# A change to a kernel

A Trainium2 kernel in raw Bass. Each change is traced through the code before it is run; then its result is given, and at the end why.

## The inputs

From the reference program:

~~~python
kernel_name = 'mk_seq_preln_d1_jaxref_r4_f01435'
_drawn_inputs = setup_inputs
def setup_inputs(seed: int=0):
    np.random.seed(seed)
    _w = jnp.asarray
    def _L0_attn_setup():
        import jax, jax.numpy as jnp
        import numpy as np
        BLOCK_H = 32
        BLOCK_W = 32
        N_FEAT = 1024
        K_FEAT = 1024
        key = jax.random.key(seed)
        k1, k2, k3 = jax.random.split(key, 3)
        data = jax.random.normal(k1, (4, 256, K_FEAT), dtype=jnp.float32)
        weight = jax.random.normal(k2, (N_FEAT, K_FEAT), dtype=jnp.float32) * 0.02
        nb, kb = (N_FEAT // BLOCK_H, K_FEAT // BLOCK_W)
        block_pattern = jax.random.randint(k3, (nb, kb), 0, 2, dtype=jnp.int32)
        mask = jnp.repeat(jnp.repeat(block_pattern, BLOCK_H, axis=0), BLOCK_W, axis=1)
        return {'data': data, 'weight': weight, 'mask': mask}
    _L0_attn_in = _L0_attn_setup()
    def _L0_ffn_setup():
        import jax, jax.numpy as jnp
        import numpy as np
        TOP_K = 2
        key = jax.random.key(seed)
        k0, k1, k2 = jax.random.split(key, 3)
        B, S, D, H, E = (4, 512, 1024, 1024, 8)
        sc = 1.0 / np.sqrt(D).astype(np.float32)
        x = jax.random.normal(k0, (B, S, D), dtype=jnp.float32)
        W_gate = jax.random.normal(k1, (D, E), dtype=jnp.float32) * sc
        b_gate = jnp.zeros((E,), dtype=jnp.float32)
        W_e = jax.random.normal(k2, (E, D, H), dtype=jnp.float32) * sc
        b_e = jnp.zeros((E, H), dtype=jnp.float32)
        return {'x': x, 'W_gate': W_gate, 'b_gate': b_gate, 'W_e': W_e, 'b_e': b_e}
    _L0_ffn_in = _L0_ffn_setup()
    _d = {'L0_attn_data': _L0_attn_in['data'], 'L0_attn_weight': _L0_attn_in['weight'], 'L0_attn_mask': _L0_attn_in['mask'], 'L0_ffn_W_gate': _L0_ffn_in['W_gate'], 'L0_ffn_b_gate': _L0_ffn_in['b_gate'], 'L0_ffn_W_e': _L0_ffn_in['W_e'], 'L0_ffn_b_e': _L0_ffn_in['b_e']}
    _x0 = _d['L0_attn_data']
    _d['L0_attn_data'] = jax.random.normal(jax.random.fold_in(jax.random.key(seed), 1), (4, 512, 1024), dtype=_x0.dtype)
    del _x0
    return _d
def setup_inputs(seed=0):
    import zlib
    import numpy as np
    out = dict(_drawn_inputs(seed))
    spreads = {'L0_ffn_b_gate': (0.0, 0.1), 'L0_ffn_b_e': (0.0, 0.1)}
    factors = {}
    for name, (base, spread) in spreads.items():
        noise = np.random.default_rng([zlib.crc32(name.encode()), seed]).standard_normal(out[name].shape)
        drawn = base * np.exp(spread * noise) if base else spread * noise
        out[name] = jnp.asarray(drawn.astype(out[name].dtype))
    for name, factor in factors.items():
        out[name] = (out[name] * factor).astype(out[name].dtype)
    return out
~~~

## The kernel

This version passes the check below. Parts that the changes do not touch are left out, as marked.

~~~python
from contextlib import ExitStack
import concourse.bass as bass
from concourse import mybir
F32 = mybir.dt.float32
F32R = mybir.dt.float32r
F16 = mybir.dt.float16
I32 = mybir.dt.int32
ALU = mybir.AluOpType
ACT = mybir.ActivationFunctionType
AX = mybir.AxisListType
P = 128
EPS = 1e-5
TOP_K = 2
HI, LO = 0, 1
GATHER, ADD = 0, 1
PASSES = [(HI, HI), (HI, LO), (LO, HI)]
def build(nc, data, weight, mask, w_gate, b_gate, w_e, b_e, out):
    N_TOK, D = data.shape
    N_EXP, _, H = w_e.shape
    KT = D // P
    NB = N_TOK // P
    HALF = 512
    NH = H // HALF
    NT = D // P
    SUB = 32
    NSUB = D // SUB
    JB = N_TOK // P
    NC = N_EXP * JB
    N_BLOCKS = (TOP_K * N_TOK + N_EXP * (P - 1)) // P
    assert D == 1024 and H == D and weight.shape == (D, D) and NC == P and N_EXP == 8
    HD = D // 2
    ctx = ExitStack()
    with ctx:
        x2_rows = nc.dram_tensor("x2_rows", (N_TOK, D), F32, kind="Internal").ap()
        cursor = [(nc.sbuf_base + 63) // 64 * 64]
        def at(name, shape, dt, offset):
            return nc.alloc_sbuf_tensor_at(name, shape, dt, offset=offset)
        def sb(name, shape, dt):
            size = 1
            for s in shape[1:]:
                size *= s
            size *= 2 if dt == F16 else 4
            t = at(name, shape, dt, cursor[0])
            cursor[0] += (size + 31) // 32 * 32
            return t
        slot_base = cursor[0]
        slots = sb("slots", [P, 2, 2, KT, H], F32R)
# ... lines 48 to 54 left out
        xr_offset = cursor[0]
        xr = sb("xr", [P, 2, D], F32)
        xT = sb("xT", [P, 2, 2, KT, P], F32R)
        x2 = sb("x2", [P, 2, D], F32)
        x2T = sb("x2T", [P, KT, P], F32)
        ident = sb("ident", [P, P], F32)
# ... lines 61 to 63 left out
        tri = sb("tri", [P, P], F16)
        ones16 = sb("ones16", [P, P], F16)
        lane = sb("lane", [P, P], F16)
        lane_first = sb("lane_first", [P, JB], F32)
        tri_e = sb("tri_e", [P, N_EXP, N_EXP], F32)
        upto = sb("upto", [P, N_EXP], F32)
        eminus = sb("eminus", [P, 2], F32)
        tok = sb("tok", [P, 1], F32)
        spare = sb("spare", [P, 1], F32)
# ... lines 73 to 83 left out
        st = sb("st", [P, 2, 2, 6], F32)
# ... lines 85 to 93 left out
        count = sb("count", [P, N_EXP], F32)
# ... lines 95 to 100 left out
        blk_tok = sb("blk_tok", [P, N_EXP, JB], F16)
        queue = sb("queue", [P, NC], F32)
        end, cursor[0] = cursor[0], xr_offset
        act_row = sb("act_row", [P, N_EXP, JB], F32)
        act_col = sb("act_col", [P, 2], F32)
        act_c16 = sb("act_c16", [P, 2], F16)
        queueT = sb("queueT", [P, P], F32)
        pick = sb("pick", [P, N_BLOCKS], F32)
        meta_in = sb("meta_in", [P, N_BLOCKS + N_EXP], F16)
        empty = sb("empty", [P, N_BLOCKS], F32)
        tok_of = sb("tok_of", [P, N_BLOCKS], I32)
        tok_at = sb("tok_at", [P, 2, 2], I32)
        e_of = sb("e_of", [P, N_BLOCKS], I32)
        slot_of = sb("slot_of", [P, N_BLOCKS], I32)
        ready_of = sb("ready_of", [P, N_BLOCKS], I32)
        through = sb("through", [P, N_EXP], I32)
        assert cursor[0] <= xr_offset + 2 * D * 4 and end <= nc.sbuf_usable_end
        def ps(name, shape, dt=F32):
            return ctx.enter_context(nc.psum_tensor(name, shape, dt))
        psT = ps("psT", [P, 2, KT, P])
        psO = ps("psO", [P, NH, HALF])
        psG = ps("psG", [P, HALF])
        psS = ps("psS", [P, HALF])
        psN = psS[:, 0:2 * N_EXP].rearrange("p (a e) -> p a e", e=N_EXP)
        psF = [psO[0:N_EXP, 1, :], psS[0:N_EXP, :]]
        psU = psG[:, 64:64 + KT * N_EXP]
        psW = psG[:, 256:256 + N_EXP]
        psL = psT[:, 1, KT // 2, 0:2 * N_EXP]
        psQ = psT[:, 1, 0, :]
        def sem(name):
            return ctx.enter_context(nc.semaphore(name))
        def even_odd(name):
            return [sem(name + "_even"), sem(name + "_odd")]
        s_const, s_vconst, s_small = sem("s_const"), sem("s_vconst"), sem("s_small")
        s_spare = sem("s_spare")
        s_w = [sem(f"s_w{r}") for r in range(NT)]
        s_m = [sem(f"s_m{r}") for r in range(NT)]
        l_x, l_xr, l_raw, l_raw0, l_bias = (even_odd(n) for n in ("l_x", "l_xr", "l_raw", "l_raw0", "l_bias"))
        l_x1, l_x2, l_gather, l_add = (even_odd(n) for n in ("l_x1", "l_x2", "l_gather", "l_add"))
        c_msum, c_em, c_wm, c_wlo = sem("c_msum"), sem("c_em"), sem("c_wm"), sem("c_wlo")
        c_group, c_wt, c_whi = sem("c_group"), sem("c_wt"), sem("c_whi")
        c_st1, c_ln1, c_t1, c_xhi, c_xlo = sem("c_st1"), sem("c_ln1"), sem("c_t1"), sem("c_xhi"), sem("c_xlo")
        c_mm, c_res, c_st2, c_ln2 = sem("c_mm"), sem("c_res"), sem("c_st2"), sem("c_ln2")
# ... lines 144 to 147 left out
        c_top, c_pos, c_hot, c_ids, c_queue = sem("c_top"), sem("c_pos"), sem("c_hot"), sem("c_ids"), sem("c_queue")
        c_tab_d, c_tab_p = sem("c_tab_d"), sem("c_tab_p")
        c_hi0, c_lo0, c_split = sem("c_hi0"), sem("c_lo0"), sem("c_split")
        c_turn, c_rhi, c_rlo, c_half = sem("c_turn"), sem("c_rhi"), sem("c_rlo"), sem("c_half")
        c_tok_g, c_tok_a = sem("c_tok_g"), sem("c_tok_a")
        c_out, c_seed = sem("c_out"), sem("c_seed")
        ST, TOP, HOT, RS1, RS2 = 3, 12, 8, 5, 4
        def w_half_of(r):
            return 1 if r == 0 else r % 2
        block = ctx.enter_context(nc.Block())
        NCONST = 19
        PASS_AT = NT // 2
        X1_AT = NT - 2
        @block.sync
        def _(eng):
            def load_x(t):
                if t >= 2:
                    eng.wait_ge(c_t1, t - 1)
                eng.dma_start(xb[:, t % 2, :], data[t * P:(t + 1) * P, :]).then_inc(l_x[t % 2], 16)
            for r in range(NT):
                rows = slice(r * P, (r + 1) * P)
                if r == 1:
                    load_x(0)
                if r == X1_AT - 1:
                    load_x(1)
                eng.dma_start(mask_stage[:, r, :], mask[rows, :]).then_inc(s_m[r], 16)
                eng.dma_start(w_stage[:, r, :], weight[rows, :]).then_inc(s_w[r], 16)
            eng.wait_ge(s_const, NCONST)
            eng.dma_start(out[N_TOK:N_TOK + P, :], raw[:, 0, :]).then_inc(s_spare, 16)
            eng.wait_ge(s_spare, 16)
            for i in range(-1, NB + 1):
                if 0 <= i < NB:
                    p = i % 2
                    if i >= 2:
                        eng.wait_ge(l_x1[p], 16 * (i // 2))
                        eng.wait_ge(c_ln2, i - 1)
                    eng.dma_start(xr[:, p, :], data[i * P:(i + 1) * P, :]).then_inc(l_xr[p], 16)
                if 0 <= i - 1:
                    p = (i - 1) % 2
                    eng.wait_ge(c_res, NH * i)
                    eng.dma_start(out[(i - 1) * P:i * P, :], xr[:, p, :]).then_inc(l_x1[p], 16)
                if 0 <= i < NB:
                    p, kt = i % 2, i // 2
                    if i >= 2:
                        eng.wait_ge(c_lo0, i - 1)
                    eng.dma_start(raw[:, p, 0:HALF], w_e[0, kt * P:(kt + 1) * P, p * HALF:(p + 1) * HALF]).then_inc(l_raw0[p], 16)
                if 2 <= i + 3 < NB:
                    load_x(i + 3)
                if 0 <= i - 1:
                    p = (i - 1) % 2
                    eng.wait_ge(c_ln2, i)
                    eng.dma_start(x2_rows[(i - 1) * P:i * P, :], x2[:, p, :]).then_inc(l_x2[p], 16)
            def load_bias(e):
                eng.dma_start(bias_slot[:, e % 2, :], b_e[e, :].partition_broadcast(P)).then_inc(l_bias[e % 2], 16)
            load_bias(0)
            eng.wait_ge(c_lo0, NB)
            for e in range(1, N_EXP):
                for kt in range(KT):
                    n = KT * (e - 1) + kt
                    if n >= 2:
                        eng.wait_ge(c_split, 2 * KT + 2 * (n - 1))
                    eng.dma_start(raw[:, kt % 2, :], w_e[e, kt * P:(kt + 1) * P, :]).then_inc(l_raw[kt % 2], 16)
                load_bias(e)
        @block.tensor
        def _(eng):
            def one_pass(i, psum, p, moving, seeded=False):
                a, b = PASSES[i]
                for kt in range(KT):
                    last = eng.matmul(psum, xT[:, p, a, kt, :], moving(b, kt), start=(i == 0 and kt == 0 and not seeded),
                                      stop=(i == len(PASSES) - 1 and kt == KT - 1), skip_group_check=seeded)
                return last
            def products(psum, p, moving, seeded=False):
                for i in range(len(PASSES)):
                    last = one_pass(i, psum, p, moving, seeded)
                return last
# ... lines 223 to 246 left out
            def w_half(n):
                return lambda part, kt: wT[:, part, kt, n * HALF:(n + 1) * HALF]
            def project_half(t, n):
                eng.wait_ge(c_xlo, t + 1)
                if t > 0:
                    eng.wait_ge(c_res, NH * (t - 1) + n + 1)
                products(psO[:, n, :], t % 2, w_half(n)).then_inc(c_mm, 1)
# ... lines 254 to 296 left out
            for i in range(-1, NB + 2):
# ... lines 298 to 309 left out
                if 0 <= i < NB:
# ... lines 311 to 314 left out
                    for part in (HI, LO):
                        for kt in range(KT):
                            last = eng.matmul(psG[0:4 * N_EXP, 0:P], gates[:, kt, :, :, :].rearrange("p a b e -> p (a b e)"),
                                              xT[:, i % 2, part, kt, :], start=(part == HI and kt == 0),
                                              stop=(part == LO and kt == KT - 1))
                    last.then_inc(c_gate, 1)
                if 0 <= i - 1 < NB:
                    t = i - 1
                    eng.wait_ge(c_top, TOP * t + 10)
                    if t > 0:
                        eng.wait_ge(c_hot, HOT * (t - 1) + 2)
                    eng.matmul(psN[:, 0, :], tri[:], chosen[:], start=True, stop=True)
                    eng.matmul(psN[:, 1, :], ones16[:], chosen[:], start=True, stop=True).then_inc(c_pos, 1)
                if 1 <= i < NB:
                    project_half(i, 1)
            eng.wait_ge(c_tab_d, 1)
            eng.matmul(psG[:, 0:1], act_row[:].rearrange("p e j -> p (e j)"), ident[:, 0:1], start=True, stop=True).then_inc(c_tab_p, 1)
            eng.wait_ge(c_queue, NB)
            eng.transpose(psT[:, 0, 0, :], queue[:], ident[:]).then_inc(c_tab_p, 1)
            eng.wait_ge(c_tab_d, 3)
            eng.matmul(psG[:, 16:17], tri[:], act_c16[:, 0:1], start=True, stop=True).then_inc(c_tab_p, 1)
            eng.wait_ge(c_tab_d, 8)
            eng.matmul(psG[:, 64:64 + N_BLOCKS], queueT[:], pick[:], start=True, stop=True).then_inc(c_half, NH)
            eng.matmul(psG[:, 128:128 + N_BLOCKS + N_EXP], ones16[:], meta_in[:], start=True, stop=True).then_inc(c_tab_p, 1)
            eng.wait_ge(c_tab_d, 14)
            eng.wait_ge(c_lo0, NB)
            for i in range(-1, N_BLOCKS):
                b = i + 1
                if b < N_BLOCKS:
                    eng.wait_ge(l_gather[b % 2], 16 * (b // 2 + 1))
                    if b >= 2:
                        eng.wait_ge(c_rhi, 2 * (b - 1))
                    if b == 2:
                        eng.wait_ge(c_rlo, 1)
                    for kt in range(KT):
                        last = eng.transpose(psT[:, b % 2, kt, :], x2[:, b % 2, kt * P:(kt + 1) * P], ident[:])
                    last.then_inc(c_turn, 1)
                b = i
                if b >= 0:
                    s = eng.value_load(slot_of[0:1, b:b + 1], min_val=0, max_val=1)
                    ready = eng.value_load(ready_of[0:1, b:b + 1], min_val=2 * KT, max_val=2 * KT * N_EXP)
                    eng.wait_ge(c_rlo, b + 1)
                    eng.wait_ge(c_split, ready)
                    for n in range(NH):
                        cols = slice(n * HALF, (n + 1) * HALF)
                        eng.wait_ge(c_seed, NH * b + n + 1)
                        moving = lambda part, kt: slots[:, bass.ds(s, 1), part, kt, cols].rearrange("p a n -> p (a n)")
                        products(psO[:, n, :], b % 2, moving, True).then_inc(c_half, 1)
        @block.scalar
        def _(eng):
            eng.dma_start(wg[:], w_gate.rearrange("(k p) e -> p k e", p=P)).then_inc(s_small, 16)
            eng.dma_start(bg[:], b_gate.partition_broadcast(P)).then_inc(s_small, 16)
            def x_hi(t):
                eng.wait_ge(c_t1, t + 1)
                if t >= 2:
                    eng.wait_ge(c_mm, NH * (t - 1))
                eng.activation(xT[:, t % 2, HI, :, :], psT[:, 0, :, :], ACT.Copy).then_inc(c_xhi, 1)
            def norm1(t):
                eng.wait_ge(c_rs1, RS1 * (t + 1))
# ... lines 374 to 417 left out
            def seed_half(b, slot, n):
# ... lines 419 to 421 left out
                eng.activation(psO[:, n, :], bias_slot[:, bass.ds(slot, 1), cols].rearrange("p a n -> p (a n)"),
                               ACT.Copy).then_inc(c_seed, 1)
            def biases_of(b):
                slot = eng.value_load(slot_of[0:1, b:b + 1], min_val=0, max_val=1)
                ready = eng.value_load(ready_of[0:1, b:b + 1], min_val=2 * KT, max_val=2 * KT * N_EXP)
                eng.wait_ge(c_split, ready)
                return slot
            eng.wait_ge(c_mm, NH * NB)
            eng.wait_ge(c_res, NH * NB)
            eng.wait_ge(c_tab_d, 14)
            eng.wait_ge(l_bias[0], 16)
            slot = biases_of(0)
            for n in range(NH):
# ... lines 435 to 450 left out
        def _(eng):
            eng.wait_ge(s_const, NCONST)
            eng.memset(count[:], 0.0).then_inc(s_vconst, 1)
            eng.memset(queue[:], 0.0).then_inc(s_vconst, 1)
            eng.tensor_reduce(eminus[:, 0:1], upto[:], AX.X, ALU.add).then_inc(s_vconst, 1)
            eng.wait_ge(s_vconst, 3)
            eng.tensor_scalar(eminus[:, 1:2], eminus[:, 0:1], -1.0, 1.0, ALU.mult, ALU.add).then_inc(s_vconst, 1)
            def stats1(t):
                eng.wait_ge(l_x[t % 2], 16 * (t // 2 + 1))
                if t >= 2:
                    eng.wait_ge(c_rs1, RS1 * (t - 1))
                    eng.wait_ge(c_ln1, t - 1)
                if t > 0:
                    eng.wait_ge(c_st1, ST * t)
                for g in range(2):
                    eng.bn_stats(st[:, 0, g, :], xb[:, t % 2, g * HD:(g + 1) * HD]).then_inc(c_st1, 1)
                eng.wait_ge(c_st1, ST * t + 2)
                eng.bn_aggr(mv[:, 0, t % 2, :], st[:, 0, :, :].rearrange("p g s -> p (g s)")).then_inc(c_st1, 1)
            def stats2(t):
                eng.wait_ge(c_res, NH * (t + 1))
                if t >= 2:
                    eng.wait_ge(c_rs2, RS2 * (t - 1))
                if t > 0:
                    eng.wait_ge(c_st2, ST * t)
                for g in range(2):
                    eng.bn_stats(st[:, 1, g, :], xr[:, t % 2, g * HD:(g + 1) * HD]).then_inc(c_st2, 1)
                eng.wait_ge(c_st2, ST * t + 2)
                eng.bn_aggr(mv[:, 1, t % 2, :], st[:, 1, :, :].rearrange("p g s -> p (g s)")).then_inc(c_st2, 1)
            def x_lo(t):
                eng.wait_ge(c_xhi, t + 1)
                eng.tensor_tensor(xT[:, t % 2, LO, :, :], psT[:, 0, :, :], xT[:, t % 2, HI, :, :].bitcast(F32),
                                  ALU.subtract).then_inc(c_xlo, 1)
            def residual(t, n):
                cols = slice(n * HALF, (n + 1) * HALF)
                if n == 0:
                    eng.wait_ge(l_xr[t % 2], 16 * (t // 2 + 1))
                eng.wait_ge(c_mm, NH * t + n + 1)
                eng.tensor_tensor(xr[:, t % 2, cols], xr[:, t % 2, cols], psO[:, n, :], ALU.add).then_inc(c_res, 1)
            def top2(t):
# ... lines 490 to 511 left out
                eng.wait_ge(c_top, base + 8)
                eng.tensor_reduce(rank[:], gt[:], AX.X, ALU.add).then_inc(c_top, 1)
                eng.wait_ge(c_top, base + 9)
                if t > 0:
                    eng.wait_ge(c_pos, t)
                if t >= 2:
                    eng.wait_ge(c_hot, HOT * (t - 1))
                eng.tensor_scalar(chosen[:], rank[:], float(TOP_K), None, ALU.is_lt).then_inc(c_top, 1)
                eng.tensor_scalar(chosen_tok[:, t % 2, :], rank[:], float(TOP_K), tok[:, 0:1], ALU.is_lt, ALU.mult).then_inc(c_top, 1)
                eng.wait_ge(c_top, base + 11)
                eng.tensor_scalar(tok[:], tok[:], float(P), None, ALU.add).then_inc(c_top, 1)
            def one_hots(t):
                base = HOT * t
                eng.wait_ge(c_pos, t + 1)
                if t > 0:
                    eng.wait_ge(c_hot, base)
                eng.tensor_tensor(pos[:], psN[:, 0, :], count[:], ALU.add).then_inc(c_hot, 1)
                eng.wait_ge(c_hot, base + 1)
                eng.tensor_tensor(count[:], count[:], psN[:, 1, :], ALU.add).then_inc(c_hot, 1)
                eng.tensor_copy(pos_i[:], pos[:]).then_inc(c_hot, 1)
                eng.wait_ge(c_hot, base + 3)
# ... lines 533 to 544 left out
            def add_queue(t):
                eng.wait_ge(c_ids, t + 1)
                if t > 0:
                    eng.wait_ge(c_queue, t)
                eng.tensor_tensor(queue[:], queue[:], psQ, ALU.add).then_inc(c_queue, 1)
            def split_chunk(e, kt):
                n = KT * (e - 1) + kt
                c = 2 * KT + 2 * n
                eng.wait_ge(l_raw[kt % 2], 16 * (n // 2 + 1))
                eng.tensor_copy(slots[:, e % 2, HI, kt, :], raw[:, kt % 2, :]).then_inc(c_split, 1)
                eng.wait_ge(c_split, c + 1)
                eng.tensor_tensor(slots[:, e % 2, LO, kt, :], raw[:, kt % 2, :],
                                  slots[:, e % 2, HI, kt, :].bitcast(F32), ALU.subtract).then_inc(c_split, 1)
# ... lines 558 to 596 left out
            eng.wait_ge(c_gw, 2)
            eng.tensor_tensor(gates[:, :, LO, 0, :], wg[:], gates[:, :, HI, 0, :].bitcast(F32), ALU.subtract).then_inc(c_gw, 1)
            eng.tensor_tensor(gates[:, :, LO, 1, :], folded, gates[:, :, HI, 1, :].bitcast(F32), ALU.subtract).then_inc(c_gw, 1)
            for i in range(0, NB + 1):
                if i >= 1:
                    residual(i - 1, 1)
                    stats2(i - 1)
                if i + 2 < NB:
                    stats1(i + 2)
                if i >= 1:
                    top2(i - 1)
                if i + 1 < NB:
                    x_lo(i + 1)
                if i < NB:
                    residual(i, 0)
                if 0 <= i - 2 < NB - 1:
                    add_queue(i - 2)
                if i >= 1:
                    one_hots(i - 1)
            eng.wait_ge(c_hot, HOT * (NB - 1) + 2)
            for p in range(2):
                eng.wait_ge(l_x1[p], 16 * (NB // 2))
            eng.wait_ge(c_ln2, NB)
            eng.tensor_tensor(act_row[:], count[:].unsqueeze(2).to_broadcast([P, N_EXP, JB]),
                              lane_first[:].unsqueeze(1).to_broadcast([P, N_EXP, JB]), ALU.is_gt).then_inc(c_tab_d, 1)
            add_queue(NB - 1)
            eng.wait_ge(c_tab_p, 1)
            eng.tensor_copy(act_col[:, 0:1], psG[:, 0:1]).then_inc(c_tab_d, 1)
            eng.tensor_copy(act_c16[:, 0:1], psG[:, 0:1]).then_inc(c_tab_d, 1)
            eng.wait_ge(c_tab_p, 2)
            eng.tensor_copy(queueT[:], psT[:, 0, 0, :]).then_inc(c_tab_d, 1)
            eng.wait_ge(c_tab_p, 3)
            eng.tensor_copy(act_col[:, 1:2], psG[:, 16:17]).then_inc(c_tab_d, 1)
            eng.wait_ge(c_tab_d, 5)
            eng.tensor_scalar(pick[:], lane[:, 0:N_BLOCKS], act_col[:, 1:2], act_col[:, 0:1], ALU.is_equal, ALU.mult).then_inc(c_tab_d, 1)
            eng.tensor_scalar(meta_in[:, N_BLOCKS:], upto[:], act_col[:, 0:1], None, ALU.mult).then_inc(c_tab_d, 1)
            eng.wait_ge(c_tab_d, 6)
            eng.tensor_scalar(meta_in[:, 0:N_BLOCKS], pick[:], eminus[:, 1:2], None, ALU.mult).then_inc(c_tab_d, 1)
            eng.wait_ge(c_tab_p, 4)
            eng.tensor_scalar(empty[:], psG[:, 64:64 + N_BLOCKS], 0.0, spare[:, 0:1], ALU.is_equal, ALU.mult).then_inc(c_tab_d, 1)
            eng.tensor_scalar(e_of[:], psG[:, 128:128 + N_BLOCKS], float(N_EXP - 1), None, ALU.add).then_inc(c_tab_d, 1)
            eng.tensor_scalar(through[:], psG[:, 128 + N_BLOCKS:128 + N_BLOCKS + N_EXP], float(NH), float(NH), ALU.mult, ALU.add).then_inc(c_tab_d, 1)
            eng.wait_ge(c_tab_d, 10)
            eng.scalar_tensor_tensor(tok_of[:], psG[:, 64:64 + N_BLOCKS], -1.0, empty[:], ALU.add, ALU.add).then_inc(c_tab_d, 1)
            eng.tensor_scalar(slot_of[:], e_of[:], 1, None, ALU.bitwise_and).then_inc(c_tab_d, 1)
            eng.tensor_scalar(ready_of[:], e_of[:], 1.0, float(2 * KT), ALU.add, ALU.mult).then_inc(c_tab_d, 1)
            eng.wait_ge(c_mm, NH * NB)
            for kt in range(2):
                split_chunk(1, kt)
            eng.wait_ge(c_rhi, 2)
            eng.tensor_tensor(xT[:, 0, LO, :, :], psT[:, 0, :, :], xT[:, 0, HI, :, :].bitcast(F32), ALU.subtract).then_inc(c_rlo, 1)
            for kt in range(2, KT):
                if kt == KT - 1:
                    eng.wait_ge(l_bias[1], 16)
                split_chunk(1, kt)
            eng.wait_ge(c_tab_d, 14)
            for e in range(2, N_EXP):
                used = eng.value_load(through[0:1, e - 2:e - 1], min_val=NH, max_val=NH * (N_BLOCKS + 1))
                eng.wait_ge(c_half, used)
                for kt in range(KT):
                    if kt == KT - 1:
# ... lines 658 to 660 left out
        def _(eng):
            eng.memset(ident[:], 0.0).then_inc(s_const, 1)
            eng.memset(group[:], 1.0).then_inc(s_const, 1)
            eng.memset(tri[:], 1.0).then_inc(s_const, 1)
            eng.memset(ones16[:], 1.0).then_inc(s_const, 1)
            eng.memset(ones[:], 1.0).then_inc(s_const, 1)
            eng.memset(tri_e[:], 1.0).then_inc(s_const, 1)
            eng.memset(upto[:], 1.0).then_inc(s_const, 1)
            eng.memset(raw[:, 0, :], 0.0).then_inc(s_const, 1)
            eng.memset(half_neg[:], -0.5).then_inc(s_const, 1)
            eng.memset(rs[:], 0.0).then_inc(c_split, 2 * KT)
            eng.iota(lane[:], [[1, P]], base=0, channel_multiplier=0, allow_small_or_imprecise_dtypes=True).then_inc(s_const, 1)
            eng.iota(lane_first[:], [[P, JB]], base=0, channel_multiplier=0, allow_small_or_imprecise_dtypes=True).then_inc(s_const, 1)
            eng.iota(tok[:], [[0, 1]], base=1, channel_multiplier=1, allow_small_or_imprecise_dtypes=True).then_inc(s_const, 1)
            eng.wait_ge(s_const, 12)
            eng.iota(spare[:], [[0, 1]], base=N_TOK + 1, channel_multiplier=1, allow_small_or_imprecise_dtypes=True).then_inc(s_const, 1)
            eng.affine_select(out=ident[:], in_=ident[:], pattern=[[-1, P]], compare_op=ALU.not_equal, fill=1.0,
                              base=0, channel_multiplier=1).then_inc(s_const, 1)
            g4 = group[:].rearrange("p (g s) -> p g s", s=SUB)
            eng.affine_select(out=g4, in_=g4, pattern=[[-SUB, P // SUB], [0, SUB]], compare_op=ALU.is_ge, fill=0.0,
                              base=0, channel_multiplier=1).then_inc(s_const, 1)
            eng.affine_select(out=tri[:], in_=tri[:], pattern=[[1, P]], compare_op=ALU.is_ge, fill=0.0,
                              base=-1, channel_multiplier=-1).then_inc(s_const, 1)
            eng.affine_select(out=tri_e[:], in_=tri_e[:], pattern=[[1, N_EXP], [-1, N_EXP]], compare_op=ALU.is_ge,
                              fill=0.0, base=-1, channel_multiplier=0).then_inc(s_const, 1)
            eng.affine_select(out=upto[:], in_=upto[:], pattern=[[JB, N_EXP]], compare_op=ALU.is_ge, fill=0.0,
                              base=JB - 1, channel_multiplier=-1).then_inc(s_const, 1)
            eng.wait_ge(s_const, 18)
            eng.affine_select(out=g4, in_=g4, pattern=[[SUB, P // SUB], [0, SUB]], compare_op=ALU.is_ge, fill=0.0,
                              base=SUB - 1, channel_multiplier=-1).then_inc(s_const, 1)
            def inverse_std1(t):
                if t > 0:
                    eng.wait_ge(c_rs1, RS1 * t)
                    eng.wait_ge(c_ln1, t)
                eng.wait_ge(c_st1, ST * (t + 1))
                mean, var = mv[:, 0, t % 2, 0:1], mv[:, 0, t % 2, 1:2]
                std2, inverse, shift = (rs[:, 0, i:i + 1] for i in range(3))
                eng.tensor_scalar(std2, var, EPS, None, ALU.add).then_inc(c_rs1, 1)
                eng.tensor_copy(kept[:, t, 1:2], mean).then_inc(c_rs1, 1)
                eng.wait_ge(c_rs1, RS1 * t + 1)
                eng.tensor_tensor(inverse, std2, half_neg[:], ALU.pow).then_inc(c_rs1, 1)
                eng.wait_ge(c_rs1, RS1 * t + 3)
                eng.tensor_scalar(shift, mean, inverse, -1.0, ALU.mult, ALU.mult).then_inc(c_rs1, 1)
                eng.tensor_tensor(kept[:, t, 0:1], std2, inverse, ALU.mult).then_inc(c_rs1, 1)
# ... lines 705 to 727 left out
            for i in range(0, NB + 1):
# ... lines 729 to 732 left out
                if i < NB:
                    kt, cols = i // 2, slice(i % 2 * HALF, (i % 2 + 1) * HALF)
                    eng.wait_ge(c_hi0, i + 1)
                    eng.tensor_tensor(slots[:, 0, LO, kt, cols], raw[:, i % 2, 0:HALF],
                                      slots[:, 0, HI, kt, cols].bitcast(F32), ALU.subtract).then_inc(c_lo0, 1)
            def gather_rows(b):
                if b >= 2:
                    eng.wait_ge(c_turn, b - 1)
                eng.tensor_copy(tok_at[:, GATHER, b % 2:b % 2 + 1], tok_of[:, b:b + 1]).then_inc(c_tok_g, 1)
                eng.wait_ge(c_tok_g, b + 1)
                eng.indirect_dma_start(x2[:, b % 2, :], None, x2_rows,
                                       bass.IndirectOffsetOnAxis(ap=tok_at[:, GATHER, b % 2:b % 2 + 1], axis=0),
                                       bounds_check=N_TOK - 1, oob_is_err=False).then_inc(l_gather[b % 2], 16)
            for p in range(2):
                eng.wait_ge(l_x1[p], 16 * (NB // 2))
                eng.wait_ge(l_x2[p], 16 * (NB // 2))
            eng.wait_ge(s_spare, 16)
            eng.wait_ge(c_tab_d, 12)
            for b in range(2):
                gather_rows(b)
            for b in range(N_BLOCKS):
                if b + 2 < N_BLOCKS:
                    gather_rows(b + 2)
                if b + 1 < N_BLOCKS:
                    eng.wait_ge(c_rhi, 2 * (b + 2))
                    p = (b + 1) % 2
                    eng.tensor_tensor(xT[:, p, LO, :, :], x2T[:], xT[:, p, HI, :, :].bitcast(F32), ALU.subtract).then_inc(c_rlo, 1)
                if b > 0:
                    eng.wait_ge(l_add[(b - 1) % 2], 16 * ((b - 1) // 2 + 1))
                eng.tensor_copy(tok_at[:, ADD, b % 2:b % 2 + 1], tok_of[:, b:b + 1]).then_inc(c_tok_a, 1)
                eng.wait_ge(c_tok_a, b + 1)
                eng.wait_ge(c_out, NH * (b + 1))
                eng.indirect_dma_start(out, bass.IndirectOffsetOnAxis(ap=tok_at[:, ADD, b % 2:b % 2 + 1], axis=0),
                                       xb[:, b % 2, :], None, bounds_check=N_TOK + P - 1,
                                       compute_op=ALU.add).then_inc(l_add[b % 2], 16)
            for p in range(2):
                eng.wait_ge(l_add[p], 16 * ((N_BLOCKS - 1 - p) // 2 + 1))
_INS = ["L0_attn_data", "L0_attn_weight", "L0_attn_mask", "L0_ffn_W_gate", "L0_ffn_b_gate", "L0_ffn_W_e", "L0_ffn_b_e"]
def kernel(**inputs):
    import numpy as np
    import concourse.bacc as bacc
    from concourse.bass_utils import run_bass_kernel_spmd
    nc = bacc.Bacc("TRN2", target_bir_lowering=False, num_devices=1)
    B, S, D = inputs["L0_attn_data"].shape
    arrays, args = {}, []
    for name in _INS:
        a = np.ascontiguousarray(inputs[name])
        if name == "L0_attn_data":
            a = a.reshape(B * S, D)
        arrays[name] = a
        args.append(nc.dram_tensor(name, a.shape, mybir.dt.from_np(a.dtype), kind="ExternalInput").ap())
    args.append(nc.dram_tensor("rows_out", (B * S + P, D), F32, kind="ExternalOutput").ap())
    build(nc, *args)
    r = run_bass_kernel_spmd(nc, [arrays], core_ids=[0])
    return r.results[0]["rows_out"][:B * S].reshape(B, S, D)
~~~

## The check

Each version is built for the chip and then run in the instruction-level simulator with its race detector on. The run must end, and the outputs must be finite and agree with the reference within bounds. A version can fail by a data race, a semaphore race, a deadlock, NaN or inf, wrong values, a read of memory that it has not written, or a refusal by the build. The simulator fills memory that was never written with NaN and refuses most reads of bytes that still belong to an earlier tile.

## Change 1, to the kernel above

~~~diff
--- before.py
+++ after.py
@@ -12,7 +12,6 @@
 EPS = 1e-5
 TOP_K = 2
 HI, LO = 0, 1
-GATHER, ADD = 0, 1
 PASSES = [(HI, HI), (HI, LO), (LO, HI)]
 def build(nc, data, weight, mask, w_gate, b_gate, w_e, b_e, out):
     N_TOK, D = data.shape
@@ -64,7 +63,8 @@
         tri = sb("tri", [P, P], F16)
         ones16 = sb("ones16", [P, P], F16)
         lane = sb("lane", [P, P], F16)
-        lane_first = sb("lane_first", [P, JB], F32)
+        own = sb("own", [P, N_EXP], F32)
+        first_col = sb("first_col", [P, 1], F32)
         tri_e = sb("tri_e", [P, N_EXP, N_EXP], F32)
         upto = sb("upto", [P, N_EXP], F32)
         eminus = sb("eminus", [P, 2], F32)
@@ -101,7 +101,8 @@
         blk_tok = sb("blk_tok", [P, N_EXP, JB], F16)
         queue = sb("queue", [P, NC], F32)
         end, cursor[0] = cursor[0], xr_offset
-        act_row = sb("act_row", [P, N_EXP, JB], F32)
+        own_count = sb("own_count", [P, N_EXP], F32)
+        count_col = sb("count_col", [P, 1], F32)
         act_col = sb("act_col", [P, 2], F32)
         act_c16 = sb("act_c16", [P, 2], F16)
         queueT = sb("queueT", [P, P], F32)
@@ -109,12 +110,14 @@
         meta_in = sb("meta_in", [P, N_BLOCKS + N_EXP], F16)
         empty = sb("empty", [P, N_BLOCKS], F32)
         tok_of = sb("tok_of", [P, N_BLOCKS], I32)
-        tok_at = sb("tok_at", [P, 2, 2], I32)
         e_of = sb("e_of", [P, N_BLOCKS], I32)
         slot_of = sb("slot_of", [P, N_BLOCKS], I32)
         ready_of = sb("ready_of", [P, N_BLOCKS], I32)
         through = sb("through", [P, N_EXP], I32)
-        assert cursor[0] <= xr_offset + 2 * D * 4 and end <= nc.sbuf_usable_end
+        x2_third = at("x2_third", [P, D], F32, xr_offset + D * 4)
+        assert cursor[0] <= xr_offset + D * 4 and end <= nc.sbuf_usable_end
+        def rows_of(b, cols=slice(0, D)):
+            return x2_third[:, cols] if b % 3 == 2 else x2[:, b % 3, cols]
         def ps(name, shape, dt=F32):
             return ctx.enter_context(nc.psum_tensor(name, shape, dt))
         psT = ps("psT", [P, 2, KT, P])
@@ -136,7 +139,8 @@
         s_w = [sem(f"s_w{r}") for r in range(NT)]
         s_m = [sem(f"s_m{r}") for r in range(NT)]
         l_x, l_xr, l_raw, l_raw0, l_bias = (even_odd(n) for n in ("l_x", "l_xr", "l_raw", "l_raw0", "l_bias"))
-        l_x1, l_x2, l_gather, l_add = (even_odd(n) for n in ("l_x1", "l_x2", "l_gather", "l_add"))
+        l_x1, l_x2, l_add = (even_odd(n) for n in ("l_x1", "l_x2", "l_add"))
+        l_gather = [sem(f"l_gather{i}") for i in range(3)]
         c_msum, c_em, c_wm, c_wlo = sem("c_msum"), sem("c_em"), sem("c_wm"), sem("c_wlo")
         c_group, c_wt, c_whi = sem("c_group"), sem("c_wt"), sem("c_whi")
         c_st1, c_ln1, c_t1, c_xhi, c_xlo = sem("c_st1"), sem("c_ln1"), sem("c_t1"), sem("c_xhi"), sem("c_xlo")
@@ -149,13 +153,12 @@
         c_tab_d, c_tab_p = sem("c_tab_d"), sem("c_tab_p")
         c_hi0, c_lo0, c_split = sem("c_hi0"), sem("c_lo0"), sem("c_split")
         c_turn, c_rhi, c_rlo, c_half = sem("c_turn"), sem("c_rhi"), sem("c_rlo"), sem("c_half")
-        c_tok_g, c_tok_a = sem("c_tok_g"), sem("c_tok_a")
         c_out, c_seed = sem("c_out"), sem("c_seed")
         ST, TOP, HOT, RS1, RS2 = 3, 12, 8, 5, 4
         def w_half_of(r):
             return 1 if r == 0 else r % 2
         block = ctx.enter_context(nc.Block())
-        NCONST = 19
+        NCONST = 21
         PASS_AT = NT // 2
         X1_AT = NT - 2
         @block.sync
@@ -208,6 +211,8 @@
                         eng.wait_ge(c_split, 2 * KT + 2 * (n - 1))
                     eng.dma_start(raw[:, kt % 2, :], w_e[e, kt * P:(kt + 1) * P, :]).then_inc(l_raw[kt % 2], 16)
                 load_bias(e)
+            for p in range(2):
+                eng.wait_ge(l_add[p], 16 * ((N_BLOCKS - 1 - p) // 2 + 1))
         @block.tensor
         def _(eng):
             def one_pass(i, psum, p, moving, seeded=False):
@@ -327,39 +332,41 @@
                     eng.matmul(psN[:, 1, :], ones16[:], chosen[:], start=True, stop=True).then_inc(c_pos, 1)
                 if 1 <= i < NB:
                     project_half(i, 1)
-            eng.wait_ge(c_tab_d, 1)
-            eng.matmul(psG[:, 0:1], act_row[:].rearrange("p e j -> p (e j)"), ident[:, 0:1], start=True, stop=True).then_inc(c_tab_p, 1)
+            eng.wait_ge(c_tab_d, 4)
+            eng.matmul(psG[:, 16:17], tri[:], act_c16[:, 0:1], start=True, stop=True).then_inc(c_tab_p, 1)
             eng.wait_ge(c_queue, NB)
             eng.transpose(psT[:, 0, 0, :], queue[:], ident[:]).then_inc(c_tab_p, 1)
-            eng.wait_ge(c_tab_d, 3)
-            eng.matmul(psG[:, 16:17], tri[:], act_c16[:, 0:1], start=True, stop=True).then_inc(c_tab_p, 1)
-            eng.wait_ge(c_tab_d, 8)
-            eng.matmul(psG[:, 64:64 + N_BLOCKS], queueT[:], pick[:], start=True, stop=True).then_inc(c_half, NH)
+            eng.wait_ge(c_tab_d, 7)
+            eng.matmul(psG[:, 64:64 + N_BLOCKS], queueT[:], pick[:], start=True, stop=True).then_inc(c_tab_p, 1)
+            eng.wait_ge(c_tab_d, 9)
             eng.matmul(psG[:, 128:128 + N_BLOCKS + N_EXP], ones16[:], meta_in[:], start=True, stop=True).then_inc(c_tab_p, 1)
-            eng.wait_ge(c_tab_d, 14)
+            eng.sem_inc(c_half, NH)
+            def transpose_rows(b):
+                eng.wait_ge(l_gather[b % 3], 16 * (b // 3 + 1))
+                if b >= 2:
+                    eng.wait_ge(c_rhi, 2 * (b - 1))
+                if b == 2:
+                    eng.wait_ge(c_rlo, 1)
+                for kt in range(KT):
+                    last = eng.transpose(psT[:, b % 2, kt, :], rows_of(b, slice(kt * P, (kt + 1) * P)), ident[:])
+                last.then_inc(c_turn, 1)
             eng.wait_ge(c_lo0, NB)
-            for i in range(-1, N_BLOCKS):
-                b = i + 1
-                if b < N_BLOCKS:
-                    eng.wait_ge(l_gather[b % 2], 16 * (b // 2 + 1))
-                    if b >= 2:
-                        eng.wait_ge(c_rhi, 2 * (b - 1))
-                    if b == 2:
-                        eng.wait_ge(c_rlo, 1)
-                    for kt in range(KT):
-                        last = eng.transpose(psT[:, b % 2, kt, :], x2[:, b % 2, kt * P:(kt + 1) * P], ident[:])
-                    last.then_inc(c_turn, 1)
-                b = i
-                if b >= 0:
-                    s = eng.value_load(slot_of[0:1, b:b + 1], min_val=0, max_val=1)
-                    ready = eng.value_load(ready_of[0:1, b:b + 1], min_val=2 * KT, max_val=2 * KT * N_EXP)
-                    eng.wait_ge(c_rlo, b + 1)
-                    eng.wait_ge(c_split, ready)
-                    for n in range(NH):
-                        cols = slice(n * HALF, (n + 1) * HALF)
-                        eng.wait_ge(c_seed, NH * b + n + 1)
-                        moving = lambda part, kt: slots[:, bass.ds(s, 1), part, kt, cols].rearrange("p a n -> p (a n)")
-                        products(psO[:, n, :], b % 2, moving, True).then_inc(c_half, 1)
+            transpose_rows(0)
+            eng.wait_ge(c_tab_d, 15)
+            for b in range(N_BLOCKS):
+                if 1 <= b and b + 1 < N_BLOCKS:
+                    transpose_rows(b + 1)
+                s = eng.value_load(slot_of[0:1, b:b + 1], min_val=0, max_val=1)
+                ready = eng.value_load(ready_of[0:1, b:b + 1], min_val=2 * KT, max_val=2 * KT * N_EXP)
+                eng.wait_ge(c_rlo, b + 1)
+                eng.wait_ge(c_split, ready)
+                for n in range(NH):
+                    cols = slice(n * HALF, (n + 1) * HALF)
+                    eng.wait_ge(c_seed, NH * b + n + 1)
+                    moving = lambda part, kt: slots[:, bass.ds(s, 1), part, kt, cols].rearrange("p a n -> p (a n)")
+                    products(psO[:, n, :], b % 2, moving, True).then_inc(c_half, 1)
+                    if b == 0 and n == 0:
+                        transpose_rows(1)
         @block.scalar
         def _(eng):
             eng.dma_start(wg[:], w_gate.rearrange("(k p) e -> p k e", p=P)).then_inc(s_small, 16)
@@ -428,7 +435,7 @@
                 return slot
             eng.wait_ge(c_mm, NH * NB)
             eng.wait_ge(c_res, NH * NB)
-            eng.wait_ge(c_tab_d, 14)
+            eng.wait_ge(c_tab_d, 15)
             eng.wait_ge(l_bias[0], 16)
             slot = biases_of(0)
             for n in range(NH):
@@ -455,6 +462,9 @@
             eng.tensor_reduce(eminus[:, 0:1], upto[:], AX.X, ALU.add).then_inc(s_vconst, 1)
             eng.wait_ge(s_vconst, 3)
             eng.tensor_scalar(eminus[:, 1:2], eminus[:, 0:1], -1.0, 1.0, ALU.mult, ALU.add).then_inc(s_vconst, 1)
+            eng.tensor_scalar(first_col[:], eminus[:, 0:1], float(P * JB), float(-P * JB * N_EXP), ALU.mult, ALU.add).then_inc(s_vconst, 1)
+            eng.wait_ge(s_vconst, 5)
+            eng.scalar_tensor_tensor(first_col[:], spare[:], float(P), first_col[:], ALU.mult, ALU.add).then_inc(s_vconst, 1)
             def stats1(t):
                 eng.wait_ge(l_x[t % 2], 16 * (t // 2 + 1))
                 if t >= 2:
@@ -466,14 +476,14 @@
                     eng.bn_stats(st[:, 0, g, :], xb[:, t % 2, g * HD:(g + 1) * HD]).then_inc(c_st1, 1)
                 eng.wait_ge(c_st1, ST * t + 2)
                 eng.bn_aggr(mv[:, 0, t % 2, :], st[:, 0, :, :].rearrange("p g s -> p (g s)")).then_inc(c_st1, 1)
+            def stats2_half(t, n):
+                eng.wait_ge(c_res, NH * t + n + 1)
+                if n == 0 and t > 0:
+                    eng.wait_ge(c_st2, ST * t)
+                eng.bn_stats(st[:, 1, n, :], xr[:, t % 2, n * HD:(n + 1) * HD]).then_inc(c_st2, 1)
             def stats2(t):
-                eng.wait_ge(c_res, NH * (t + 1))
                 if t >= 2:
                     eng.wait_ge(c_rs2, RS2 * (t - 1))
-                if t > 0:
-                    eng.wait_ge(c_st2, ST * t)
-                for g in range(2):
-                    eng.bn_stats(st[:, 1, g, :], xr[:, t % 2, g * HD:(g + 1) * HD]).then_inc(c_st2, 1)
                 eng.wait_ge(c_st2, ST * t + 2)
                 eng.bn_aggr(mv[:, 1, t % 2, :], st[:, 1, :, :].rearrange("p g s -> p (g s)")).then_inc(c_st2, 1)
             def x_lo(t):
@@ -519,7 +529,7 @@
                 eng.tensor_scalar(chosen[:], rank[:], float(TOP_K), None, ALU.is_lt).then_inc(c_top, 1)
                 eng.tensor_scalar(chosen_tok[:, t % 2, :], rank[:], float(TOP_K), tok[:, 0:1], ALU.is_lt, ALU.mult).then_inc(c_top, 1)
                 eng.wait_ge(c_top, base + 11)
-                eng.tensor_scalar(tok[:], tok[:], float(P), None, ALU.add).then_inc(c_top, 1)
+                eng.tensor_scalar(tok[:], tok[:], float(-P), None, ALU.add).then_inc(c_top, 1)
             def one_hots(t):
                 base = HOT * t
                 eng.wait_ge(c_pos, t + 1)
@@ -600,6 +610,7 @@
             for i in range(0, NB + 1):
                 if i >= 1:
                     residual(i - 1, 1)
+                    stats2_half(i - 1, 1)
                     stats2(i - 1)
                 if i + 2 < NB:
                     stats1(i + 2)
@@ -609,6 +620,7 @@
                     x_lo(i + 1)
                 if i < NB:
                     residual(i, 0)
+                    stats2_half(i, 0)
                 if 0 <= i - 2 < NB - 1:
                     add_queue(i - 2)
                 if i >= 1:
@@ -617,27 +629,30 @@
             for p in range(2):
                 eng.wait_ge(l_x1[p], 16 * (NB // 2))
             eng.wait_ge(c_ln2, NB)
-            eng.tensor_tensor(act_row[:], count[:].unsqueeze(2).to_broadcast([P, N_EXP, JB]),
-                              lane_first[:].unsqueeze(1).to_broadcast([P, N_EXP, JB]), ALU.is_gt).then_inc(c_tab_d, 1)
+            eng.tensor_tensor(own_count[:], count[:], own[:], ALU.mult).then_inc(c_tab_d, 1)
+            eng.wait_ge(c_tab_d, 1)
+            eng.tensor_reduce(count_col[:], own_count[:], AX.X, ALU.add).then_inc(c_tab_d, 1)
+            eng.wait_ge(c_tab_d, 2)
+            eng.tensor_scalar(act_col[:, 0:1], count_col[:], first_col[:, 0:1], None, ALU.is_gt).then_inc(c_tab_d, 1)
+            eng.tensor_scalar(act_c16[:, 0:1], count_col[:], first_col[:, 0:1], None, ALU.is_gt).then_inc(c_tab_d, 1)
             add_queue(NB - 1)
             eng.wait_ge(c_tab_p, 1)
-            eng.tensor_copy(act_col[:, 0:1], psG[:, 0:1]).then_inc(c_tab_d, 1)
-            eng.tensor_copy(act_c16[:, 0:1], psG[:, 0:1]).then_inc(c_tab_d, 1)
-            eng.wait_ge(c_tab_p, 2)
-            eng.tensor_copy(queueT[:], psT[:, 0, 0, :]).then_inc(c_tab_d, 1)
-            eng.wait_ge(c_tab_p, 3)
             eng.tensor_copy(act_col[:, 1:2], psG[:, 16:17]).then_inc(c_tab_d, 1)
             eng.wait_ge(c_tab_d, 5)
             eng.tensor_scalar(pick[:], lane[:, 0:N_BLOCKS], act_col[:, 1:2], act_col[:, 0:1], ALU.is_equal, ALU.mult).then_inc(c_tab_d, 1)
+            eng.wait_ge(c_tab_p, 2)
+            eng.tensor_copy(queueT[:], psT[:, 0, 0, :]).then_inc(c_tab_d, 1)
             eng.tensor_scalar(meta_in[:, N_BLOCKS:], upto[:], act_col[:, 0:1], None, ALU.mult).then_inc(c_tab_d, 1)
             eng.wait_ge(c_tab_d, 6)
             eng.tensor_scalar(meta_in[:, 0:N_BLOCKS], pick[:], eminus[:, 1:2], None, ALU.mult).then_inc(c_tab_d, 1)
+            eng.wait_ge(c_tab_p, 3)
+            eng.tensor_scalar(empty[:], psG[:, 64:64 + N_BLOCKS], 0.0, spare[:, 0:1], ALU.is_equal, ALU.mult).then_inc(c_tab_d, 1)
+            eng.wait_ge(c_tab_d, 10)
+            eng.scalar_tensor_tensor(tok_of[:], empty[:], float(N_TOK), psG[:, 64:64 + N_BLOCKS], ALU.add, ALU.subtract).then_inc(c_tab_d, 1)
             eng.wait_ge(c_tab_p, 4)
-            eng.tensor_scalar(empty[:], psG[:, 64:64 + N_BLOCKS], 0.0, spare[:, 0:1], ALU.is_equal, ALU.mult).then_inc(c_tab_d, 1)
             eng.tensor_scalar(e_of[:], psG[:, 128:128 + N_BLOCKS], float(N_EXP - 1), None, ALU.add).then_inc(c_tab_d, 1)
             eng.tensor_scalar(through[:], psG[:, 128 + N_BLOCKS:128 + N_BLOCKS + N_EXP], float(NH), float(NH), ALU.mult, ALU.add).then_inc(c_tab_d, 1)
-            eng.wait_ge(c_tab_d, 10)
-            eng.scalar_tensor_tensor(tok_of[:], psG[:, 64:64 + N_BLOCKS], -1.0, empty[:], ALU.add, ALU.add).then_inc(c_tab_d, 1)
+            eng.wait_ge(c_tab_d, 12)
             eng.tensor_scalar(slot_of[:], e_of[:], 1, None, ALU.bitwise_and).then_inc(c_tab_d, 1)
             eng.tensor_scalar(ready_of[:], e_of[:], 1.0, float(2 * KT), ALU.add, ALU.mult).then_inc(c_tab_d, 1)
             eng.wait_ge(c_mm, NH * NB)
@@ -649,7 +664,7 @@
                 if kt == KT - 1:
                     eng.wait_ge(l_bias[1], 16)
                 split_chunk(1, kt)
-            eng.wait_ge(c_tab_d, 14)
+            eng.wait_ge(c_tab_d, 15)
             for e in range(2, N_EXP):
                 used = eng.value_load(through[0:1, e - 2:e - 1], min_val=NH, max_val=NH * (N_BLOCKS + 1))
                 eng.wait_ge(c_half, used)
@@ -666,14 +681,14 @@
             eng.memset(ones[:], 1.0).then_inc(s_const, 1)
             eng.memset(tri_e[:], 1.0).then_inc(s_const, 1)
             eng.memset(upto[:], 1.0).then_inc(s_const, 1)
+            eng.memset(own[:], 1.0).then_inc(s_const, 1)
             eng.memset(raw[:, 0, :], 0.0).then_inc(s_const, 1)
             eng.memset(half_neg[:], -0.5).then_inc(s_const, 1)
             eng.memset(rs[:], 0.0).then_inc(c_split, 2 * KT)
             eng.iota(lane[:], [[1, P]], base=0, channel_multiplier=0, allow_small_or_imprecise_dtypes=True).then_inc(s_const, 1)
-            eng.iota(lane_first[:], [[P, JB]], base=0, channel_multiplier=0, allow_small_or_imprecise_dtypes=True).then_inc(s_const, 1)
-            eng.iota(tok[:], [[0, 1]], base=1, channel_multiplier=1, allow_small_or_imprecise_dtypes=True).then_inc(s_const, 1)
+            eng.iota(tok[:], [[0, 1]], base=N_TOK, channel_multiplier=-1, allow_small_or_imprecise_dtypes=True).then_inc(s_const, 1)
             eng.wait_ge(s_const, 12)
-            eng.iota(spare[:], [[0, 1]], base=N_TOK + 1, channel_multiplier=1, allow_small_or_imprecise_dtypes=True).then_inc(s_const, 1)
+            eng.iota(spare[:], [[0, 1]], base=0, channel_multiplier=1, allow_small_or_imprecise_dtypes=True).then_inc(s_const, 1)
             eng.affine_select(out=ident[:], in_=ident[:], pattern=[[-1, P]], compare_op=ALU.not_equal, fill=1.0,
                               base=0, channel_multiplier=1).then_inc(s_const, 1)
             g4 = group[:].rearrange("p (g s) -> p g s", s=SUB)
@@ -685,7 +700,11 @@
                               fill=0.0, base=-1, channel_multiplier=0).then_inc(s_const, 1)
             eng.affine_select(out=upto[:], in_=upto[:], pattern=[[JB, N_EXP]], compare_op=ALU.is_ge, fill=0.0,
                               base=JB - 1, channel_multiplier=-1).then_inc(s_const, 1)
-            eng.wait_ge(s_const, 18)
+            eng.affine_select(out=own[:], in_=own[:], pattern=[[-JB, N_EXP]], compare_op=ALU.is_ge, fill=0.0,
+                              base=0, channel_multiplier=1).then_inc(s_const, 1)
+            eng.wait_ge(s_const, 19)
+            eng.affine_select(out=own[:], in_=own[:], pattern=[[JB, N_EXP]], compare_op=ALU.is_ge, fill=0.0,
+                              base=JB - 1, channel_multiplier=-1).then_inc(s_const, 1)
             eng.affine_select(out=g4, in_=g4, pattern=[[SUB, P // SUB], [0, SUB]], compare_op=ALU.is_ge, fill=0.0,
                               base=SUB - 1, channel_multiplier=-1).then_inc(s_const, 1)
             def inverse_std1(t):
@@ -736,37 +755,31 @@
                     eng.tensor_tensor(slots[:, 0, LO, kt, cols], raw[:, i % 2, 0:HALF],
                                       slots[:, 0, HI, kt, cols].bitcast(F32), ALU.subtract).then_inc(c_lo0, 1)
             def gather_rows(b):
-                if b >= 2:
-                    eng.wait_ge(c_turn, b - 1)
-                eng.tensor_copy(tok_at[:, GATHER, b % 2:b % 2 + 1], tok_of[:, b:b + 1]).then_inc(c_tok_g, 1)
-                eng.wait_ge(c_tok_g, b + 1)
-                eng.indirect_dma_start(x2[:, b % 2, :], None, x2_rows,
-                                       bass.IndirectOffsetOnAxis(ap=tok_at[:, GATHER, b % 2:b % 2 + 1], axis=0),
-                                       bounds_check=N_TOK - 1, oob_is_err=False).then_inc(l_gather[b % 2], 16)
+                if b >= 3:
+                    eng.wait_ge(c_turn, b - 2)
+                eng.indirect_dma_start(rows_of(b), None, x2_rows,
+                                       bass.IndirectOffsetOnAxis(ap=tok_of[:, b:b + 1], axis=0),
+                                       bounds_check=N_TOK - 1, oob_is_err=False).then_inc(l_gather[b % 3], 16)
             for p in range(2):
                 eng.wait_ge(l_x1[p], 16 * (NB // 2))
                 eng.wait_ge(l_x2[p], 16 * (NB // 2))
             eng.wait_ge(s_spare, 16)
-            eng.wait_ge(c_tab_d, 12)
-            for b in range(2):
+            eng.wait_ge(c_tab_d, 11)
+            for b in range(3):
                 gather_rows(b)
             for b in range(N_BLOCKS):
-                if b + 2 < N_BLOCKS:
-                    gather_rows(b + 2)
                 if b + 1 < N_BLOCKS:
                     eng.wait_ge(c_rhi, 2 * (b + 2))
                     p = (b + 1) % 2
                     eng.tensor_tensor(xT[:, p, LO, :, :], x2T[:], xT[:, p, HI, :, :].bitcast(F32), ALU.subtract).then_inc(c_rlo, 1)
+                if b + 3 < N_BLOCKS:
+                    gather_rows(b + 3)
                 if b > 0:
                     eng.wait_ge(l_add[(b - 1) % 2], 16 * ((b - 1) // 2 + 1))
-                eng.tensor_copy(tok_at[:, ADD, b % 2:b % 2 + 1], tok_of[:, b:b + 1]).then_inc(c_tok_a, 1)
-                eng.wait_ge(c_tok_a, b + 1)
                 eng.wait_ge(c_out, NH * (b + 1))
-                eng.indirect_dma_start(out, bass.IndirectOffsetOnAxis(ap=tok_at[:, ADD, b % 2:b % 2 + 1], axis=0),
+                eng.indirect_dma_start(out, bass.IndirectOffsetOnAxis(ap=tok_of[:, b:b + 1], axis=0),
                                        xb[:, b % 2, :], None, bounds_check=N_TOK + P - 1,
                                        compute_op=ALU.add).then_inc(l_add[b % 2], 16)
-            for p in range(2):
-                eng.wait_ge(l_add[p], 16 * ((N_BLOCKS - 1 - p) // 2 + 1))
 _INS = ["L0_attn_data", "L0_attn_weight", "L0_attn_mask", "L0_ffn_W_gate", "L0_ffn_b_gate", "L0_ffn_W_e", "L0_ffn_b_e"]
 def kernel(**inputs):
     import numpy as np
~~~

### Trace

1. The diff, in order.
- Constants: `GATHER, ADD`, `lane_first`, `act_row`, `tok_at`, `c_tok_g` and `c_tok_a` go. `own`, `first_col`, `own_count`, `count_col` and `x2_third` (over `xr[:, 1]`) come. `l_gather` becomes three semaphores, and `NCONST` becomes 21.
- Sync: final `l_add` waits added.
- Tensor: the `act_row` matmul goes; the table matmuls get new waits (4, 7, 9) and counts; `sem_inc(c_half, NH)` is separate; `transpose_rows(1)` moves between block 0's halves.
- Scalar: 14 becomes 15.
- Vector: `first_col` computed, `stats2_half` split off, `tok` counts down, table section reordered with 15 increments.
- Pool: `own` built, `tok` and `spare` rebased, gathers three deep and reading `tok_of` directly.

2. Does `s_const` reach 21? Ten memsets on it (ident, group, tri, ones16, ones, tri_e, upto, own, raw, half_neg), plus the `lane` and `tok` iotas, give 12, which matches `wait_ge(s_const, 12)`. Then spare 13, ident 14, g4 15, tri 16, tri_e 17, upto 18, own 19. The wait for 19 precedes the second `own` (20) and second g4 (21), so the in-place selects follow their first passes. The total agrees.

3. Values of the new columns, with JB = 16. `eminus[:,0]` is 8 - p//16. `first_col` is 2048*(8 - p//16) - 16384 + 128p = 128*(p%16). `own` is 1 exactly where e = p//16. `count_col` is therefore that expert's count, and `is_gt` gives the former activity flag per column (e, j). `s_vconst` is 3, 4, 5, then `wait_ge(s_vconst, 5)` before `first_col` is reread. Correct.

4. Token encoding. `tok` starts at 2048 - p and drops 128 per block, so a stored value is v = 2048 - token, in 1..2048, exact in FP16. `tok_of` = (empty + 2048) - v = token. For v = 0, `empty` is p and the result is 2048 + p, a spare row, even at p = 0. Only one tensor input of that `scalar_tensor_tensor` is PSUM, which is legal.

5. Space of the alias region: 32+32+32+32+512+160+96+160+160+160+160+160+32 = 1728 bytes, below D*4 = 4096. Writers wait `l_x1` on both parities and `c_ln2 >= NB`, so the `xr` users are finished. Pool's gather into `x2_third` waits `l_x1` and `l_x2`. Skipped lanes there hold old finite `xr` rows or finite rows of an earlier gather.

6. The `stats2_half` split. Per t the increments are half 0, half 1, aggregate: 3 = ST. Trip t=0: half 0 at `c_res >= 1`, half 1 at 2, aggregate at `c_st2 >= 2`. For t=1, half 0 waits `c_st2 >= 3`, the previous aggregate, before overwriting `st[:, 1, 0, :]`. At t=15 the wait is 45. It holds.

7. Gather ring, N_BLOCKS = 5112 // 128 = 39. Blocks 0, 1, 2 use `x2[0]`, `x2[1]`, `x2_third`. Block 3 waits `c_turn >= 1`, when block 0's transposes are done; block 38 waits 36, which is block 35. `l_gather[b % 3]` is awaited at 16*(b//3+1), and a slot's next gather waits for its transpose, so two in-flight DMAs never share a semaphore. `tok_of` is complete at `c_tab_d >= 11` and never rewritten.

8. Can the moved `transpose_rows(1)` deadlock? Printed Scalar code seeds both halves of block 0 in `for n in range(NH)` before its later loop. Tensor's products for n = 0 need `c_rlo >= 1`, which Vector gives after `c_rhi >= 2` of block 0. No printed line makes those depend on `c_turn >= 2`. The rest of Scalar's loop (`rows_hi`) is left out. No printed cycle exists.

9. `sem_inc(c_half, NH)` is issued once, ahead of all product increments on the same engine. The awaited values still start at NH. The Trainium skill warns that such an increment is no completion signal for an earlier matmul, but readers of the table results wait `c_tab_p`, so nothing reads through it.

10. Table section counts on Vector: own_count 1, count_col 2, act_col 3, act_c16 4, act_col[1] 5, pick 6, queueT 7, meta high 8, meta low 9, empty 10, tok_of 11, e_of 12, through 13, slot_of 14, ready_of 15. Tensor: `psG[:, 16:17]` at 4 gives `c_tab_p` 1; the queue transpose gives 2; `psG[:, 64:103]` at 7 gives 3; `psG[:, 128:175]` at 9 gives 4. Every operand is written before its read.

11. Does PSUM bank use stay exclusive here? `psG` is [128, 512] F32, exactly one 2 KiB bank, and each of these accesses covers all four quadrants.
- The first matmul is read by increment 5, and the next write waits for 7: ordered.
- The matmul at 64:103 gives `c_tab_p` 3. Vector then runs `empty`, reading `psG[:, 64:64 + N_BLOCKS]`, after only `eng.wait_ge(c_tab_p, 3)`.
- Tensor's next matmul writes `psG[:, 128:...]` after `eng.wait_ge(c_tab_d, 9)`. Value 9 comes from the instruction before `empty`.

12. Is there an indirect order? `empty` does not wait for `c_tab_p` 4, and the write does not wait for 10 or 11. `tok_of` also reads that bank after `wait_ge(c_tab_d, 10)` alone; `wait_ge(c_tab_p, 4)` comes only after it. So both Vector reads are unordered with the TensorE write. Before the change, both matmuls preceded `c_tab_p` 4 and `empty` waited for 4. The columns are disjoint, but the Trainium skill's PSUM page says collisions go by bank and quadrant, disjoint columns included, and asks for a guard by bank.

13. Can they meet in time? Increments 8 and 9 are short operations that run beside the pick matmul, so 9 may be present when that matmul finishes. The metadata matmul then follows it immediately, while `c_tab_p` 3 releases `empty`. The window is open.

14. End waits: Sync takes over both `l_add` totals, 16*20 and 16*19, and Pool still waits for add b-1 before add b. Nothing is lost.

15. Weighing: indices, counts, values and slots agree. The one fault is the pair on bank `psG`, the metadata matmul against `empty` and `tok_of`. The bytes do not overlap, so values would likely be right unless the conflict is checked by bank. The forecast is a data race of the PSUM bank kind, with the remaining doubt in how the detector treats disjoint columns.

Verdict before the run: it fails with a data race (chance of passing: 29 in 100).

### Result

The version failed with a data race.

~~~text
PsumBankConflict: PSUM bank conflict (core 0): DVE READ(psG) and the earlier PE WRITE(psG) both use PSUM bank 6, partitions 0-31, and nothing orders them: the earlier instruction is PE instruction #1429 and engine DVE is only synchronized with PE instructions through #1428.
Prior Instruction I-2109 :  PE Matmult wait:S[c_tab_d]>=9 out=[dt.float32@psG_set+128:[[512, 128], [1, 47]]] in=[dt.float16@meta_in_110_set:[[47, 128], [1, 47]], dt.float16@ones16_65_set:[[128, 128], [1, 128]]] start_tensor_calc=True stop_tensor_calc=True tile_size=(128, 128) tile_position=(0, 0)  update:S[c_tab_p]++1
Current Instruction I-15859 : DVE TensorScalarPtr wait:S[c_tab_p]>=3 out=[dt.float32@empty_111_set:[[39, 128], [1, 39]]] in=[dt.float32@psG_set+64:[[512, 128], [1, 39]], 0, dt.float32@spare_73_set:[[1, 128], [1, 1]]] op0=AluOpType.is_equal reverse0=False op1=AluOpType.mult reverse1=False apply_transpose=False is_tensor_scalar_addr=False is_scalar_tensor_tensor=False is_tensor_tensor_scan=False negate_second_output=False  update:S[c_tab_d]++1
~~~

## Trying a fix

Step 12 found it: the `DVE READ(psG)` is `empty` at `c_tab_p` >= 3, the earlier PE write is the metadata matmul at `c_tab_d` >= 9. Delaying that matmul until `tok_of` gives 11 orders both reads and keeps indices early; moving `wait_ge(c_tab_p, 4)` would not.

~~~diff
--- before.py
+++ after.py
@@ -339,5 +339,5 @@
             eng.wait_ge(c_tab_d, 7)
             eng.matmul(psG[:, 64:64 + N_BLOCKS], queueT[:], pick[:], start=True, stop=True).then_inc(c_tab_p, 1)
-            eng.wait_ge(c_tab_d, 9)
+            eng.wait_ge(c_tab_d, 11)
             eng.matmul(psG[:, 128:128 + N_BLOCKS + N_EXP], ones16[:], meta_in[:], start=True, stop=True).then_inc(c_tab_p, 1)
             eng.sem_inc(c_half, NH)
~~~

Count 11 covers `meta_in` (9) and the two bank readers, `empty` (10) and `tok_of` (11). Neither reader needs `c_tab_p` 4, so no cycle forms; `e_of` and `through` still wait for the matmul. No count or space total changes. The remaining doubt is a later fault hidden so far, in the gather ring of three or in the left-out Scalar loop around the moved `transpose_rows(1)`. Chance of passing: 85 in 100.

The patched version passed the check.

The pass confirms the cause. The patch cures it: 9 becoming 11 puts `empty` and `tok_of` before the matmul, and both orders are needed. It gives up the overlap of that matmul with these reads. Moving `wait_ge(c_tab_p, 4)` ahead of `empty` would also order both reads; it would only hold back the indices. The simulator passed it; the patched version was not run on a chip.

## Why change 1 failed

The rule is to guard PSUM by bank and quadrant; disjoint columns do not separate two engines. It stands in the Trainium skill's PSUM page, and the check applies it here. Before the change, the wait of `empty` for `c_tab_p` 4 protected both reads.

By that page a chip would be harmed when the two accesses overlap: `PSUM_COLLISION` and possibly wrong read data. Whether the timing meets there was not run.

The trace in hindsight. The forecast was right, and steps 11 and 12 decided it. The result settles the doubt of step 15 over disjoint columns: the detector reports by bank and partitions. It does not settle whether the accesses meet in time on a chip, as step 13 argues. Step 8 is wrong to call the seeding of block 0 printed: the body of that Scalar `for n in range(NH):` is left out, as is the later loop, so the step rests on left-out lines. The patched version keeps `transpose_rows(1)` between the halves and ended, which answers the deadlock question in the simulator. The message names only `empty`; that `tok_of` needs the same order, as step 12 says, is read from the code.

To carry over. When a change lowers a semaphore wait so that one engine's access to PSUM may start earlier, list the accesses of other engines to the same bank and quadrant that the old wait ordered, and check that each is still ordered before or after it, even at disjoint columns.
